# A change to a kernel

A Trainium2 kernel in raw Bass. Each change is traced through the code before it is run; then its result is given, and at the end why.

## The inputs

From the reference program:

~~~python
kernel_name = 'mk_gps_d1_gnn_r8_17e58e'
~~~

The reference program's inputs, by name, type and shape:

~~~text
x: float32 [1250, 512]
src: int32 [21250]
dst: int32 [21250]
edge_weight: float32 [21250]
L0_gnn_Wm: float32 [512, 256]
L0_gnn_bm: float32 [256]
L0_gnn_W1: float32 [512, 128]
L0_gnn_b1: float32 [128]
L0_gnn_gamma: float32 [128]
L0_gnn_beta: float32 [128]
L0_gnn_W2: float32 [128, 512]
L0_gnn_b2: float32 [512]
L0_mix_Wq: float32 [512, 512]
L0_mix_bq: float32 [512]
L0_mix_Wk: float32 [512, 512]
L0_mix_bk: float32 [512]
L0_mix_Wv: float32 [512, 512]
L0_mix_bv: float32 [512]
L0_mix_Wp: float32 [512, 512]
L0_mix_bp: float32 [512]
L0_ffn_Ws: float32 [512, 8]
L0_ffn_bs: float32 [8]
L0_ffn_W1: float32 [8, 512, 256]
L0_ffn_b1: float32 [8, 256]
L0_ffn_W2: float32 [8, 256, 512]
L0_ffn_b2: float32 [8, 512]
~~~

## The kernel

This version passes the check below. Parts that the changes do not touch are left out, as marked.

~~~python
from contextlib import ExitStack
import numpy as np
import concourse.bass as bass
import concourse.mybir as mybir
# ... lines 5 to 10 stand in the diff
X = mybir.AxisListType.X
N, D, NE = 1250, 512, 21250
TP, NT = 125, 10
KD = D // 128
H, DH = 8, 64
MD, GH = D // 2, D // 4
E, F = 8, 256
KF = F // 128
EC = NE // TP
# ... lines 20 to 26 left out
WIN = 250
NW = N // WIN
AW = WIN + 1
NB = NT * NW
GC = 10
# ... lines 32 to 38 stand in the diff
WB0, WBANKS, IDLE_IN, IDLE_OUT = 2, 4, 6, 7
TRASH, SPARE = NB * AW, 4
HALF = 112
CONSTS, CW = {}, 0
for _n, _w in (("ident", 128), ("ones", 128), ("cols", WIN), ("buck", NB), ("chunks", 2), ("trash", 1),
               ("tag", NT), ("prefer", NT * E), ("chunk", NC * E), ("eps", 1)):
# ... lines 45 to 51 stand in the diff
for _n, _w in (("q", D), ("k", D), ("p", D), ("g2", D), ("s", E), ("m", MD)):
    BIAS[_n] = (BW, _w)
    BW += _w
BIAS1, BIAS2 = BIAS["p"][0], BIAS["m"][0]
SMALL, SW = {}, 0
for _n, _w in (("gamma", 1), ("beta", 1), ("g1", 1), ("b1", KF * E), ("ws", KD * E), ("w2g", D)):
    SMALL[_n] = (SW, _w)
    SW += _w
FOLD, FW = {}, 0
for _n, _w in (("wmt", 2 * D), ("w1g", KD * GH), ("bm", 2)):
    FOLD[_n] = (FW, _w)
    FW += _w
REGION = 41184
WN = 3 * D
WP = WN + MD
LOTS = [(2 * i, min(2 * i + 2, NG)) for i in range((NG + 1) // 2)]
def build(nc, x, edge_src, edge_dst, edge_w, consts, halves, biases, small, fold, wqkv, wp, bvt, w1f, w2f, b2f, out):
    with ExitStack() as ctx:
        def sb(name, shape, dt=F32):
# ... lines 71 to 77 stand in the diff
        bia = sb("bia", [128, BW])
        sml = sb("sml", [128, SW])
        rec_all = sb("rec", [128, NT * D])
        rec = rec_all[0:TP, :].rearrange("p (t n) -> p t n", t=NT)
        bv_col = sb("bv_col", [128, KD])
        xn = sb("xn", [TP, 2, D])
        def const(name):
            a, w = CONSTS[name]
            return cst[:, a:a + w]
        def half(name):
            a, w = HALVES[name]
            return hlf[:, a:a + w]
        def bias(name):
# ... lines 91 to 95 left out
        ident, ones = const("ident"), const("ones")
        ones_row, zero_col = half("ones")[0:1, :], half("before")[0:1, 0:1]
        base = (nc.sbuf_usable_end - 4 * REGION) // 32 * 32
        def place(name, col, shape, dt=F32):
            return nc.alloc_sbuf_tensor_at(name, shape, dt, offset=base + 4 * col)
# ... lines 101 to 109 left out
        fld = place("fld", 29656, [128, FW])
        wp_raw = place("wp_raw", 32216, [128, KD, D])
        wp_hi = place("wp_hi", 34264, [128, KD, D], F32R)
        wp_lo = place("wp_lo", 36312, [128, KD, D], F32R)
        qT = place("qT", 0, [128, KD, N])
# ... lines 115 to 121 stand in the diff
        s_hi = place("s_hi", E0 + 5464, [TP, EC], I32)
        d_hi = place("d_hi", E0 + 5640, [TP, EC], I32)
        bucket = place("bucket", E0 + 5816, [TP, EC])
# ... lines 125 to 137 stand in the diff
        upd = place("upd", 27584, [TP, 2, D])
        x2T = place("x2T", 28608, [128, 2, KD, TP])
        w1_sb = [place("w1a", 36568, [128, KD // 2, E * F]), place("w1b", 20480, [128, KD // 2, E * F])]
        w2_hi = place("w2_hi", 0, [128, KF, E * D], F32R)
        w2_raw = place("w2_raw", 8192, [128, KF, E * D])
# ... lines 143 to 160 left out
        top = sb("top", [TP, 4])
# ... lines 162 to 167 left out
        hsum = sb("hsum", [TP, 2, H])
        hrec = sb("hrec", [TP, 2, H])
        ctxd = sb("ctxd", [128, 4, 130])
        rden = sb("rden", [TP, 2, 2, 2])
        counts = sb("counts", [NG + 1, NB], F16)
# ... lines 173 to 179 stand in the diff
        rs = sb("rs", [TP, NT])
        rse = sb("rse", [TP, NT])
        rinv = sb("rinv", [TP, NT])
        valid = sb("valid", [TP, NT])
        oh16 = sb("oh16", [TP, NT, E], F16)
# ... lines 185 to 193 left out
        rc_i = sb("rc_i", [TP, 2, NT], I32)
# ... lines 195 to 197 left out
        banks = ctx.enter_context(nc.psum_tensor("banks", [128, 8, 512], F32))
        bank = [banks[:, i, :] for i in range(8)]
        def pre_at(g):
            return bank[6 if g == 1 else 1][0:TP, 0:GC * NB]
        def ctx_at(k):
            return bank[7][:, k * 129:(k + 1) * 129] if k < 3 else bank[2][:, 0:129]
        def num_at(t, half):
            return bank[((3, 2), (4, 7))[t % 2][half]][0:TP, 0:260].rearrange("p (k n) -> p k n", k=2)
        def turn_at(n):
            return bank[n % 3]
        def hid_at(w):
            return bank[3 + w][:, 0:WIN]
# ... lines 210 to 213 left out
        def piece(a, i):
            half = E * D // 2
            return a[:, i // 2, i % 2 * half:(i % 2 + 1) * half]
# ... lines 217 to 219 left out
        ld_const, ld_half, ld_edge, ld_w, ld_bias, ld_small, ld_fold = (
            sem("ld_const"), sem("ld_half"), sem("ld_edge"), sem("ld_w"), sem("ld_bias"), sem("ld_small"),
            sem("ld_fold"))
        ld_x = [sem("ld_x0"), sem("ld_x1")]
        ld_wp, ld_w1, ld_b2, ld_bias2 = sem("ld_wp"), sem("ld_w1"), sem("ld_b2"), sem("ld_bias2")
        ld_wk = [sem(f"ld_wk{k}") for k in range(KD)]
        ld_w2k = [sem(f"ld_w2k{i}") for i in range(4)]
        ld_rec = [sem(f"ld_rec{r}") for r in range(RING)]
# ... lines 228 to 235 stand in the diff
        pre_ps, pick_ok, lot_ok = sem("pre_ps"), sem("pick_ok"), sem("lot_ok")
        fold_ps, fold_hi, fold_ok, foldb_ok = sem("fold_ps"), sem("fold_hi"), sem("fold_ok"), sem("foldb_ok")
        w_hi_ok, w_lo_ok, xT_lo_ok, wp_hi_ok, wp_lo_ok, aoT_lo_ok = (
            sem("w_hi_ok"), sem("w_lo_ok"), sem("xT_lo_ok"), sem("wp_hi_ok"), sem("wp_lo_ok"), sem("aoT_lo_ok"))
        stat_ok, var_ok, std_ok, xn_ok, xT_ps, xT_ok = (
            sem("stat_ok"), sem("var_ok"), sem("std_ok"), sem("xn_ok"), sem("xT_ps"), sem("xT_ok"))
        q_ps, k_ps, v_ps, m_ps = sem("q_ps"), sem("k_ps"), sem("v_ps"), sem("m_ps")
        q_got, k_got, v_ok, m_ok = sem("q_got"), sem("k_got"), sem("v_ok"), sem("m_ok")
        shifted, exp_ok, soft_ok, qT_ps, qT_ok, ctx_ps, ctx_ok, ctx_ok1, ctxd_zero = (
            sem("shifted"), sem("exp_ok"), sem("soft_ok"), sem("qT_ps"), sem("qT_ok"), sem("ctx_ps"), sem("ctx_ok"),
            sem("ctx_ok1"), sem("ctxd_zero"))
# ... lines 247 to 253 stand in the diff
            sem("hid_ps"), sem("hidc_ok"), sem("hn_ps"), sem("hvar_ok"), sem("hstd_ok"), sem("hn_ok"), sem("hT_ps"),
            sem("hidT_ok"), sem("upd_ps"), sem("upd_ok"), sem("relu_ok"), sem("x1_ok"))
        var2_ok, std2_ok, x2_ok, x2T_ps, x2T_ok, log_ps, log_ok, lexp_ok, oh_ok, rank_ps = (
            sem("var2_ok"), sem("std2_ok"), sem("x2_ok"), sem("x2T_ps"), sem("x2T_ok"), sem("log_ps"),
            sem("log_ok"), sem("lexp_ok"), sem("oh_ok"), sem("rank_ps"))
        fac_ok, fac_st, tab_ok, ctab_ps, id_ok, exp_of = (
            sem("fac_ok"), sem("fac_st"), sem("tab_ok"), sem("ctab_ps"), sem("id_ok"), sem("exp_of"))
        w2_hi_ok, w2_lo_ok, w2_lo_ok0, hT_hi_ok, hT_lo_ok = (
            sem("w2_hi_ok"), sem("w2_lo_ok"), sem("w2_lo_ok0"), sem("hT_hi_ok"), sem("hT_lo_ok"))
        xs_ok, xsT_ps, xsT_ok, h_ps, h_ok, hc_ps, gelu_ok, y_ps, y_ok, o_ok = (
            sem("xs_ok"), sem("xsT_ps"), sem("xsT_ok"), sem("h_ps"), sem("h_ok"), sem("hc_ps"), sem("gelu_ok"),
            sem("y_ps"), sem("y_ok"), sem("o_ok"))
        v_step = sem("v_step")
        lot_of = [next(i for i, (a, b) in enumerate(LOTS) if a <= g < b) for g in range(NG)]
# ... lines 268 to 270 left out
        def ctx_copies(copy, h):
            s = slice(64 * h, 64 * h + 64)
            got = bank[7][s, 0:387].rearrange("p (k n) -> p k n", k=3)
            copy(ctxd[s, 0:3, s], got[:, :, s])
            copy(ctxd[s, 0:3, 128 + h], got[:, :, 128])
# ... lines 276 to 279 left out
        def _(sp):
            def edges(v):
                return v.rearrange("(p c) -> p c", p=TP)
            split(sp, lambda a, b: src_i[a:b], lambda a, b: edges(edge_src)[a:b], ld_edge)
            split(sp, lambda a, b: dst_i[a:b], lambda a, b: edges(edge_dst)[a:b], ld_edge)
            split(sp, lambda a, b: wraw[a:b], lambda a, b: edges(edge_w)[a:b], ld_w)
            sp.dma_start(cst[:, :], consts).then_inc(ld_const, 16)
# ... lines 287 to 293 stand in the diff
                split(sp, lambda a, b: rec[a:b, t0:t0 + 5, :], lambda a, b: xv[a:b, t0:t0 + 5, :], ld_x[h])
            sp.dma_start(fld[:, :], fold).then_inc(ld_fold, 16)
            for k in range(KD):
                sp.dma_start(w_raw[:, k, :], wqkv[:, k, :]).then_inc(ld_wk[k], 16)
            sp.dma_start(bia[:, 0:BIAS1], biases[0:BIAS1].partition_broadcast(128)).then_inc(ld_bias, 16)
            sp.dma_start(wp_raw[:, :, :], wp).then_inc(ld_wp, 16)
            sp.dma_start(bv_col[:, :], bvt).then_inc(ld_wp, 16)
            sp.dma_start(bia[:, BIAS1:BIAS2], biases[BIAS1:BIAS2].partition_broadcast(128)).then_inc(ld_bias2, 16)
            sp.dma_start(sml[:, :], small).then_inc(ld_small, 16)
            sp.wait_ge(mix_ps, NT)
            sp.wait_ge(slot_st, 16 * EC)
            sp.dma_start(got[:, :, :], slots.rearrange("(p c) k -> p c k", p=128)).then_inc(ld_got, 16)
            sp.dma_start(w1_sb[0][:, :, :], w1f[:, 0:KD // 2, :]).then_inc(ld_w1, 16)
            sp.wait_ge(hid_ps, NW)
            for i in range(4):
                sp.dma_start(piece(w2_raw, i), piece(w2f, i)).then_inc(ld_w2k[i], 16)
            sp.dma_start(w1_sb[1][:, :, :], w1f[:, KD // 2:KD, :]).then_inc(ld_w1, 16)
            sp.dma_start(b2_sb[:, :], b2f.partition_broadcast(128)).then_inc(ld_b2, 16)
            for t in range(NT):
                sp.wait_ge(x1_ok, t + 1)
                split(sp, lambda a, b: x1_rows[t * TP + a:t * TP + b, 0:D], lambda a, b: rec[a:b, t, :], x1_st)
            sp.wait_ge(fac_ok, 1)
            sp.dma_start(x1_rows.rearrange("(t p) n -> p t n", p=TP)[:, :, D:W_ROW],
                         factors[:, :, :]).then_inc(fac_st, 16)
# ... lines 318 to 325 stand in the diff
                for c in range(g * GC, (g + 1) * GC):
                    pool.indirect_dma_start(slots, bass.IndirectOffsetOnAxis(ap=row_i[:, c:c + 1], axis=0),
                                            record[:, c, :], None).then_inc(slot_st, 16)
            pool.wait_ge(bp_ok, NT)
            for t in range(NT):
# ... lines 331 to 333 left out
            pool.tensor_tensor(piece(w2_lo, 0), piece(w2_raw, 0), piece(w2_hi, 0), ALU.subtract).then_inc(w2_lo_ok0, 1)
# ... lines 335 to 337 left out
            def gather(c):
                if c >= RING:
                    pool.wait_ge(o_ok, c - RING + 1)
                pool.indirect_dma_start(rec_c[:, c % RING, :], None, x1_rows,
                                        bass.IndirectOffsetOnAxis(ap=get_i[:, c:c + 1], axis=0)
# ... lines 343 to 345 left out
            for c in range(NC):
                pool.wait_ge(o_ok, c + 1)
                pool.indirect_dma_start(out, bass.IndirectOffsetOnAxis(ap=out_i[:, c:c + 1], axis=0),
# ... lines 349 to 355 left out
        def _(pe):
            pe.wait_ge(ld_const, 16)
            pe.wait_ge(ld_half, 16)
            pe.wait_ge(top_col, 1)
            pe.transpose(bank[3][0:1, 0:TP], top[:, 0:1], ident[0:TP, 0:TP]).then_inc(top_row, 1)
            for g in range(NG):
                pe.wait_ge(hot_ok, g // 4 + 1 if g < 16 else 4)
                a = NG - 1 - g
                mm = pe.matmul(bank[2][0:NG + 1, 0:GC * NB], half("strip")[0:TP, a:a + NG + 1],
                               hot[:, g * GC:(g + 1) * GC, :].rearrange("p c b -> p (c b)"),
                               start=(g == 0), stop=(g == NG - 1))
            mm.then_inc(count_ps, 1)
            pe.wait_ge(top_val, 1)
            pe.matmul(bank[4][0:TP, 0:1], ones[0:1, 0:TP], top[0:1, 2:3], start=True, stop=True).then_inc(top_bc, 1)
            pe.wait_ge(count_ok, 1)
            pe.matmul(bank[3][0:TP, 256:256 + NB], half("ones")[0:NG + 1, :], counts[:, :],
                      start=True, stop=True).then_inc(total_ps, 1)
            def prefix(g):
# ... lines 374 to 377 left out
                pe.matmul(p3, half("before")[0:TP, :], hg, start=True, stop=False, skip_group_check=True)
                for s in range(1, GC):
                    pe.matmul(p3[:, s:GC, :], half("ones")[0:TP, :], hg[:, 0:GC - s, :], start=False, stop=False,
                              skip_group_check=True)
                if g == 0:
                    pe.wait_ge(first_ok, 1)
                pe.matmul(p3, half("upto")[0:NG + 1, g:g + 1].to_broadcast([NG + 1, TP]),
                          counts[:, :].unsqueeze(1).to_broadcast([NG + 1, GC, NB]), start=False, stop=True,
                          skip_group_check=True).then_inc(pre_ps, 1)
# ... lines 387 to 389 left out
            for m in range(KD):
                for k in range(2):
                    mm = pe.matmul(bank[(5, 7)[m // 2]][:, m % 2 * MD:(m % 2 + 1) * MD].rearrange("p (a n) -> p a n", a=2),
                                   wmt[:, k, m * 128:(m + 1) * 128], w1g[:, :, k, :],
                                   start=(k == 0 and m % 2 == 0), stop=(k == 1), skip_group_check=True)
            mm.then_inc(fold_ps, 1)
            pe.wait_ge(top_sb, 1)
# ... lines 397 to 442 left out
            def context(t):
# ... lines 444 to 453 left out
                for k in range(KD):
                    kk = k_sb[:, r, k * 128:(k + 1) * 128]
                    first, last = t == 0 and k == 0, t == NT - 1
                    mm = pe.matmul(ctx_at(k), kk, v_sb[:, r, k, :], start=first or (t == 0 and k == 3), stop=last,
                                   skip_group_check=True)
# ... lines 459 to 468 left out
            def bias_row(k):
                return pe.matmul(bank[6][0:TP, :], bv_col[:, k:k + 1].to_broadcast([128, TP]), wp_raw[:, k, :],
# ... lines 471 to 494 left out
            def mix_out(t):
# ... lines 496 to 499 left out
                if t == 0:
                    pe.wait_ge(wp_hi_ok, 1)
                    pe.wait_ge(wp_lo_ok, KD)
                    pe.wait_ge(pick_ok, NG)
# ... lines 504 to 521 left out
            for c in range(NCH):
                i = c % BATCH
                if i == 0:
                    h, o = c // HALF, c % HALF
                    n = min(BATCH, NCH - c)
                    pe.load(at[0:n], at_i[h:h + 1, o:o + n])
                    pe.load(at[BATCH:BATCH + n], at_i[2 + h:3 + h, o:o + n])
                b_in = pe.snap(at[i], min_val=WB0, max_val=WB0 + WBANKS - 1)
                b_new = pe.snap(at[BATCH + i], min_val=WB0, max_val=IDLE_IN)
                if c >= WBANKS:
                    pe.wait_ge(win_ok, c - WBANKS + 1)
# ... lines 533 to 540 stand in the diff
                if n >= 3:
                    m = n - 3
                    pe.wait_ge(turn_a if m % 2 == 0 else turn_v, m // 2 + 1)
                for j in range(lo, hi):
                    mm = pe.transpose(turn_at(n)[0:TP, (j - lo) * TP:(j - lo + 1) * TP],
                                      adjw[:, t, j // 2, j % 2 * TP:(j % 2 + 1) * TP], ident[0:TP, 0:TP])
                mm.then_inc(turn_ps, 1)
            def inward(t):
                for w in range(NW):
                    pe.matmul(hid_at(w), msg[:, t, GH:MD], adjw[:, t, w, 0:WIN], start=(t == 0),
                              stop=False, skip_group_check=True)
            pe.wait_ge(mix_ok, NT)
            pe.wait_ge(win_ok, NCH)
# ... lines 554 to 559 left out
            def outward(w, half_):
                for j in range(5 * half_, 5 * half_ + 5):
                    mm = pe.matmul(hid_at(w), msg[:, j, 0:GH], adjT[:, j, w * WIN:(w + 1) * WIN], start=False,
                                   stop=(j == NT - 1), skip_group_check=True)
# ... lines 564 to 593 left out
            def route(t):
                pe.wait_ge(x2T_ok, t + 1)
                pe.wait_ge(hidT_ok, min(t // 2 + 3, NW))
                for k in range(KD):
                    mm = pe.matmul(bank[1][0:TP, 256 + t * E:256 + (t + 1) * E], x2T[:, t % 2, k, :], ws[:, k, :],
                                   start=(k == 0), stop=(k == KD - 1), skip_group_check=True)
# ... lines 600 to 640 left out
            def up(c):
# ... lines 642 to 645 left out
                for k in range(KD):
                    mm = pe.matmul(bank[1][:, 0:F], xsT[:, c % 2, k, :], w1_sb[k // 2][:, k % 2, bass.ds(e * F, F)],
# ... lines 648 to 657 left out
            def down(c, e):
# ... lines 659 to 665 left out
                split_product(bank[3 + c % 2][:, :],
                              [((hT_hi[:, c % 2, f, :], hT_lo[:, c % 2, f, :]),
                                (w2_hi[:, f, bass.ds(e * D, D)], w2_lo[:, f, bass.ds(e * D, D)]))
# ... lines 669 to 682 left out
        def _(dve):
            steps = [0]
            def own_step(ins):
                ins.then_inc(v_step, 1)
                steps[0] += 1
                dve.wait_ge(v_step, steps[0])
            dve.wait_ge(ld_edge, 64)
            dve.tensor_scalar(s_hi[:, :], src_i[:, :], float(DIV), None, ALU.mult)
            own_step(dve.tensor_scalar(d_hi[:, :], dst_i[:, :], float(DIV), None, ALU.mult))
            dve.tensor_scalar(s_hi[:, :], s_hi[:, :], 17, None, ALU.logical_shift_right)
            own_step(dve.tensor_scalar(d_hi[:, :], d_hi[:, :], 18, None, ALU.logical_shift_right))
            dve.scalar_tensor_tensor(bucket[:, :], s_hi[:, :], float(NW), d_hi[:, :], ALU.mult, ALU.add)
            dve.scalar_tensor_tensor(record[:, :, 0], s_hi[:, :], -float(TP), src_i[:, :], ALU.mult, ALU.add)
            dve.scalar_tensor_tensor(record[:, :, 1], d_hi[:, :], -float(WIN), dst_i[:, :], ALU.mult, ALU.add)
# ... lines 697 to 703 stand in the diff
                dve.tensor_tensor(hot[:, a:b, :], const("buck")[0:TP, :].unsqueeze(1).to_broadcast([TP, b - a, NB]),
                                  bucket[:, a:b].unsqueeze(2).to_broadcast([TP, b - a, NB]),
                                  ALU.is_equal).then_inc(hot_ok, 1)
                if i == 0:
                    dve.wait_ge(top_row, 1)
                    own_step(dve.tensor_reduce(top[0:1, 1:2], bank[3][0:1, 0:TP], X, ALU.max))
                    dve.tensor_scalar(top[0:1, 2:3], top[0:1, 1:2], 0.0, -1.0, ALU.max, ALU.mult).then_inc(top_val, 1)
            dve.wait_ge(count_ps, 1)
            with nc.allow_low_precision(reason="whole numbers up to GC * TP, exact in float16"):
                dve.tensor_reduce(counts[:, :], bank[2][0:NG + 1, 0:GC * NB].rearrange("p (c b) -> p b c", c=GC), X,
                                  ALU.add).then_inc(count_ok, 1)
            dve.memset(prs[:, 2, :], 0.0)
            dve.wait_ge(top_bc, 1)
            dve.tensor_copy(top[:, 3:4], bank[4][0:TP, 0:1]).then_inc(top_sb, 1)
            dve.wait_ge(total_ps, 1)
            own_step(dve.tensor_scalar(pr_i[:, 0, :], bank[3][0:TP, 256:256 + NB], float(CH - 1), None, ALU.add))
# ... lines 720 to 723 left out
            own_step(dve.tensor_tensor(prs[0:1, 2, :], prs[0:1, 1, :], prs[0:1, 0, :], ALU.subtract))
            dve.tensor_scalar(counts[0:1, :], prs[0:1, 2, :], float(CH), None, ALU.mult).then_inc(first_ok, 1)
            def pick(g):
                dve.wait_ge(pre_ps, g + 1)
                own_step(dve.tensor_tensor(picked[:, :, :], pre_at(g).rearrange("p (c b) -> p c b", c=GC),
                                           hot[:, g * GC:(g + 1) * GC, :], ALU.mult))
                with nc.allow_low_precision(reason="whole numbers below SLOTS, one of them not zero"):
                    dve.tensor_reduce(slot_i[:, g * GC:(g + 1) * GC], picked[:, :, :], X, ALU.add).then_inc(pick_ok, 1)
                dve.wait_ge(pick_ok, g + 1)
            def finish_lot(i):
# ... lines 734 to 737 left out
                own_step(dve.tensor_scalar(bucket[:, a:b], s_hi[:, a:b], -float(SLOTS - 1), None, ALU.mult))
                dve.scalar_tensor_tensor(row_i[:, a:b], slot_i[:, a:b], float(NCH), bucket[:, a:b], ALU.mult,
                                         ALU.add).then_inc(lot_ok, 1)
            dve.wait_ge(slot_zero, 16)
# ... lines 742 to 744 left out
            ends = prs[:, 1:2, :].to_broadcast([TP, 2, NB])
            chunks = const("chunks")[0:TP, :].unsqueeze(2).to_broadcast([TP, 2, NB])
            dve.tensor_scalar(some[:, :], prs[:, 0, :], 0.0, None, ALU.is_gt)
            dve.tensor_tensor(of_b[:, 0, :, :], ends, chunks, ALU.is_le)
            dve.tensor_tensor(of_b[:, 2, :, :], ends, chunks, ALU.is_equal)
            own_step(dve.scalar_tensor_tensor(of_b[:, 3, :, :], ends, -1.0, chunks, ALU.add, ALU.is_equal))
            own_step(dve.tensor_tensor(of_b[:, 1, :, :], of_b[:, 0, :, :],
                                       some[:, :].unsqueeze(1).to_broadcast([TP, 2, NB]), ALU.mult))
            own_step(dve.tensor_reduce(of_c[:, 0:4, :], of_b[:, :, :, :], X, ALU.add))
            dve.tensor_copy(bank_i[:, 0, :], of_c[:, 1, :])
            dve.tensor_scalar(of_c[:, 4, :], of_c[:, 0, :], float(NB - 1), float(AW), ALU.min, ALU.mult)
            own_step(dve.tensor_scalar(of_c[:, 2:4, :], of_c[:, 2:4, :], 1.0, None, ALU.min))
            dve.tensor_copy(of_c[0:1, 2, 0:1], ones[0:1, 0:1])
            own_step(dve.tensor_scalar(bank_i[:, 1, :], bank_i[:, 0, :], WBANKS - 1, None, ALU.bitwise_and))
            own_step(dve.tensor_scalar(of_c[:, 0, :], bank_i[:, 1, :], float(WB0), None, ALU.add))
            dve.scalar_tensor_tensor(of_b[:, 0, 0, 0:2], of_c[:, 0, :], -float(IDLE_IN), of_c[:, 2, :], ALU.add, ALU.mult)
            dve.scalar_tensor_tensor(of_b[:, 0, 0, 2:4], of_c[:, 0, :], -float(IDLE_OUT), of_c[:, 3, :], ALU.add, ALU.mult)
            own_step(dve.scalar_tensor_tensor(of_b[:, 0, 0, 4:6], of_c[:, 4, :], const("trash")[0:TP, :], of_c[:, 3, :],
                                              ALU.subtract, ALU.mult))
            dve.tensor_scalar(of_c[:, 1, :], of_b[:, 0, 0, 0:2], float(IDLE_IN), None, ALU.add)
            dve.tensor_scalar(of_c[:, 2, :], of_b[:, 0, 0, 2:4], float(IDLE_OUT), None, ALU.add)
            own_step(dve.tensor_scalar(of_c[:, 3, :], of_b[:, 0, 0, 4:6], const("trash")[0:TP, :], None, ALU.add))
# ... lines 767 to 780 left out
            dve.tensor_copy(bias("m"), bank[4][0:TP, 0:MD]).then_inc(foldb_ok, 1)
            dve.wait_ge(own_ps, 1)
            dve.tensor_copy(at_i[:, 0:TP], bank[3][0:8, 0:TP]).then_inc(at_ok, 1)
            for k in range(KD):
                dve.wait_ge(w_hi_ok, k + 1)
                dve.tensor_tensor(w_lo[:, k, 0:WN], w_raw[:, k, :], w_hi[:, k, 0:WN], ALU.subtract).then_inc(w_lo_ok, 1)
            for i in range(2):
                dve.wait_ge(fold_hi, i + 1)
                dve.tensor_tensor(w_lo[:, 2 * i:2 * i + 2, WN:WP], bank[(5, 7)[i]][:, :].rearrange("p (k n) -> p k n", k=2),
                                  w_hi[:, 2 * i:2 * i + 2, WN:WP], ALU.subtract).then_inc(fold_ok, 1)
            dve.wait_ge(std_ok, 1)
            own_step(dve.reciprocal(rstd[:, :], std[:, :]))
            def norm(t):
                if t >= 2:
                    dve.wait_ge(xT_ps, t - 1)
                dve.tensor_scalar(xn[:, t % 2, :], rec[:, t, 0:D], mv[:, t, 0:1], rstd[:, t:t + 1],
                                  ALU.subtract, ALU.mult).then_inc(xn_ok, 1)
            def xT_split(t):
                dve.wait_ge(xT_ok, t + 1)
                dve.tensor_tensor(xT_lo[:, t % 2, :, :], bank[0][:, 0:KD * TP].rearrange("p (k n) -> p k n", k=KD),
                                  xT_hi[:, t % 2, :, :], ALU.subtract).then_inc(xT_lo_ok, 1)
# ... lines 802 to 808 left out
            for t in range(NT):
# ... lines 810 to 813 left out
                def shift(i, b, a, ps, got_):
                    dve.wait_ge(ps, t + 1)
                    dve.tensor_tensor(a, bank[3 + i][0:TP, :], bias(b), ALU.add).then_inc(got_, 1)
                    dve.wait_ge(got_, t + 1)
                    own_step(dve.tensor_reduce(hmax[:, i, :], heads[i], X, ALU.max))
                    dve.tensor_tensor(heads[i], heads[i], hmax[:, i, :].unsqueeze(2).to_broadcast([TP, H, DH]),
                                      ALU.subtract).then_inc(shifted, 1)
                g = 2 * t + 2
                if g < NG:
# ... lines 823 to 825 left out
                if g + 1 < NG:
                    pick(g + 1)
                if g < NG:
# ... lines 829 to 834 left out
                dve.tensor_tensor(msg[:, t, :], bank[6][0:TP, 0:MD], bias("m"), ALU.add).then_inc(m_ok, 1)
                dve.wait_ge(exp_ok, 2 * t + 2)
                own_step(dve.reciprocal(hrec[:, :, :], hsum[:, :, :]))
                for i in range(2):
                    last = dve.tensor_tensor(heads[i], heads[i], hrec[:, i, :].unsqueeze(2).to_broadcast([TP, H, DH]),
                                             ALU.mult)
                last.then_inc(soft_ok, 1)
            dve.wait_ge(wp_hi_ok, 1)
            for k in range(KD):
                dve.tensor_tensor(wp_lo[:, k, :], wp_raw[:, k, :], wp_hi[:, k, :], ALU.subtract).then_inc(wp_lo_ok, 1)
            dve.wait_ge(ctx_ps, NT)
            ctx_copies(dve.tensor_copy, 0).then_inc(ctx_ok, 1)
            def aoT_split(t):
                dve.wait_ge(aoT_ok, t + 1)
                dve.tensor_tensor(xT_lo[:, t % 2, :, :], bank[5 + t % 2][:, 0:KD * TP].rearrange("p (k n) -> p k n", k=KD),
                                  xT_hi[:, t % 2, :, :], ALU.subtract).then_inc(aoT_lo_ok, 1)
            def attend(t):
# ... lines 852 to 854 left out
                for hf in range(2):
                    last = dve.reciprocal(rden[:, hf, :, :], num_at(t, hf)[:, :, 128:130])
                own_step(last)
                for hf in range(2):
                    last = dve.tensor_tensor(
                        ao[:, t % 2, hf * 256:(hf + 1) * 256].rearrange("p (k h d) -> p k h d", k=2, h=2),
                        num_at(t, hf)[:, :, 0:128].rearrange("p k (h d) -> p k h d", h=2),
                        rden[:, hf, :, :].unsqueeze(3).to_broadcast([TP, 2, 2, DH]), ALU.mult)
                last.then_inc(num_used, 1)
# ... lines 864 to 868 left out
            for t in range(NT):
                attend(t)
                if t == 0:
                    dve.wait_ge(row_ps, 1)
                    dve.wait_ge(ld_bias2, 16)
                    dve.tensor_tensor(bias("p"), bias("p"), bank[6][0:TP, :], ALU.add).then_inc(row_ok, 1)
# ... lines 875 to 881 left out
            dve.memset(adj[:, :], 0.0).then_inc(adj_zero, 1)
            mix_add(NT - 2)
            mix_add(NT - 1)
            dve.memset(d_hot[:, :, WIN:AW], 1.0)
            for t in range(NT):
# ... lines 887 to 898 stand in the diff
            own_step(dve.tensor_scalar(rse[:, :], rs[:, :], 1e-6, None, ALU.add))
            own_step(dve.reciprocal(rinv[:, :], rse[:, :]))
            dve.engine_nop().then_inc(rinv_ok, 1)
            def turn_copy(n):
                t, part_ = n // 3, n % 3
# ... lines 904 to 908 left out
            def scale_adj(t):
                a = adjw[:, t, :, 0:WIN]
                dve.tensor_scalar(a, a, rinv[:, t:t + 1], None, ALU.mult).then_inc(odd_ok, 1)
# ... lines 912 to 918 left out
            def hid_var(w):
                dve.wait_ge(hn_ps, w + 1)
                for i in range(2):
                    last = dve.bn_stats(stat[:, 2 * w + i, :], bank[0][0:TP, i * GH:(i + 1) * GH])
                own_step(last)
                for i in range(2):
                    last = dve.bn_aggr(mv[:, 2 * w + i, :], stat[:, 2 * w + i, :])
                last.then_inc(hvar_ok, 1)
            def hid_norm(w):
# ... lines 928 to 931 left out
                for i in range(2):
                    t = 2 * w + i
                    last = dve.tensor_scalar(hid[:, w % 2, i, :], bank[0][0:TP, i * GH:(i + 1) * GH], mv[:, t, 0:1],
                                             rstd[:, t:t + 1], ALU.subtract, ALU.mult)
                last.then_inc(hn_ok, 1)
            def upd_bias(t):
# ... lines 938 to 940 left out
                dve.tensor_tensor(upd[:, t % 2, :], upd_at(t), bias("g2"), ALU.add).then_inc(upd_ok, 1)
            def x1_norm(t):
# ... lines 943 to 948 left out
                dve.tensor_scalar(xn[:, t % 2, :], rec[:, t, :], mv[:, t, 0:1], None, ALU.subtract).then_inc(x2_ok, 1)
# ... lines 950 to 965 left out
            own_step(dve.scalar_tensor_tensor(factors[:, :, 2], mv[:, :, 0], -1.0, rstd[:, :], ALU.mult, ALU.mult))
# ... lines 967 to 980 left out
            dve.tensor_tensor(oh16[:, :, :], prefer, over_e(best[:, :]), ALU.is_equal).then_inc(oh_ok, 1)
            dve.tensor_tensor(oh[:, :, :], prefer, over_e(best[:, :]), ALU.is_equal)
# ... lines 983 to 991 left out
            own_step(dve.tensor_tensor(cnt[:, 3, :], cnt[:, 1, :], cnt[:, 0, :], ALU.subtract))
            own_step(dve.tensor_scalar(cnt[:, 3, :], cnt[:, 3, :], float(CH), None, ALU.mult))
            own_step(dve.tensor_tensor(eq[:, :, :], bank[7][0:TP, 0:NT * E].rearrange("p (t e) -> p t e", t=NT),
                                       cnt[:, 3:4, :].to_broadcast([TP, NT, E]), ALU.add))
            own_step(dve.tensor_tensor(eq[:, :, :], eq[:, :, :], oh[:, :, :], ALU.mult))
# ... lines 997 to 1001 left out
            dve.tensor_tensor(row_hot[:, :, :], const("cols")[0:TP, 0:CH].unsqueeze(1).to_broadcast([TP, NT, CH]),
                              posf[:, 0, :].unsqueeze(2).to_broadcast([TP, NT, CH]), ALU.is_equal)
            own_step(dve.tensor_tensor(chunk_hot[:, :, :], const("cols")[0:TP, 0:NC].unsqueeze(1).to_broadcast([TP, NT, NC]),
                                       posf[:, 1, :].unsqueeze(2).to_broadcast([TP, NT, NC]), ALU.is_equal))
            dve.tensor_tensor(chunk_tag[:, :, :], chunk_hot[:, :, :],
                              const("tag")[0:TP, :].unsqueeze(2).to_broadcast([TP, NT, NC]), ALU.mult).then_inc(tab_ok, 1)
            own_step(dve.tensor_tensor(own[:, :, :], cnt[0:1, 1:2, :].to_broadcast([1, NC, E]),
                                       const("chunk")[0:1, :].rearrange("p (c e) -> p c e", c=NC), ALU.is_le))
# ... lines 1010 to 1012 left out
            own_step(dve.tensor_scalar(idf[:, :], bank[6][:, 0:NC], -1.0, float(PADID), ALU.mult, ALU.add))
# ... lines 1014 to 1020 left out
            def finish(c):
                e = dve.value_load(own_i[0:1, c:c + 1], min_val=0, max_val=E - 1)
                dve.wait_ge(y_ps, c + 1)
                dve.tensor_tensor(y_sb[:, c % 2, :], bank[3 + c % 2][:, :], b2_sb[:, bass.ds(e * D, D)],
# ... lines 1025 to 1028 left out
                dve.scalar_tensor_tensor(o_sb[:, c % 2, :], y_sb[:, c % 2, :],
                                         rec_c[:, c % RING, R_P:R_P + 1], rec_c[:, c % RING, 0:D], ALU.mult, ALU.add).then_inc(o_ok, 1)
            def hT_split(c):
                dve.wait_ge(hT_hi_ok, c + 1)
                dve.tensor_tensor(hT_lo[:, c % 2, :, :], hT[:, c % 2, :, :], hT_hi[:, c % 2, :, :],
                                  ALU.subtract).then_inc(hT_lo_ok, 1)
            for i in range(1, 4):
                dve.wait_ge(w2_hi_ok, i + 1)
                dve.tensor_tensor(piece(w2_lo, i), piece(w2_raw, i), piece(w2_hi, i),
                                  ALU.subtract).then_inc(w2_lo_ok, 1)
# ... lines 1039 to 1043 left out
                if c + 1 < NC:
                    h_copy(c + 1)
                dve.wait_ge(ld_rec[c % RING], 16 * (c // RING + 1))
                finish(c)
        @block.scalar
# ... lines 1049 to 1055 stand in the diff
            act.wait_ge(fold_ps, 1)
            for i in range(2):
                act.activation(w_hi[:, 2 * i:2 * i + 2, WN:WP], bank[(5, 7)[i]][:, :].rearrange("p (k n) -> p k n", k=2),
                               ACT.Copy).then_inc(fold_hi, 1)
            act.wait_ge(var_ok, NT)
            act.activation(std[:, :], mv[:, :, 1], ACT.Sqrt, bias=const("eps")[0:TP, :]).then_inc(std_ok, 1)
            def x_copy(t):
# ... lines 1063 to 1065 left out
                act.activation(xT_hi[:, t % 2, :, :],
                               bank[0][:, 0:KD * TP].rearrange("p (k n) -> p k n", k=KD), ACT.Copy).then_inc(xT_ok, 1)
            def q_copy(t):
# ... lines 1069 to 1071 left out
                act.activation(qT[:, :, t * TP:(t + 1) * TP],
                               bank[0][:, 0:KD * TP].rearrange("p (k n) -> p k n", k=KD), ACT.Copy).then_inc(qT_ok, 1)
            x_copy(0)
            for t in range(NT):
                if t + 1 < NT:
                    x_copy(t + 1)
                for i, a in enumerate((q_sb[:, t, :], k_sb[:, t % 2, :])):
                    act.wait_ge(shifted, 2 * t + i + 1)
                    for h in range(H):
                        ah = a[:, h * DH:(h + 1) * DH]
                        last = act.activation(ah, ah, ACT.Exp, accum_out=hsum[:, i, h:h + 1])
                    last.then_inc(exp_ok, 1)
                if t == NT - 2:
                    act.wait_ge(ld_wp, 32)
                    act.wait_ge(pick_ok, NG)
                    act.activation(wp_hi[:, :, :], wp_raw[:, :, :], ACT.Copy).then_inc(wp_hi_ok, 1)
# ... lines 1088 to 1090 left out
                act.activation(v_sb[:, t % 2, :, 0:128], bank[5][0:TP, :].rearrange("p (k n) -> p k n", k=KD),
                               ACT.Copy).then_inc(v_ok, 1)
# ... lines 1093 to 1097 left out
            ctx_copies(lambda dst, src: act.activation(dst, src, ACT.Copy), 1).then_inc(ctx_ok1, 1)
            act.wait_ge(m_ps, NT)
            for t in range(NT):
                act.wait_ge(aoT_ps, t + 1)
                if t >= 2:
                    act.wait_ge(mix_ps, t - 1)
                act.activation(xT_hi[:, t % 2, :, :],
                               bank[5 + t % 2][:, 0:KD * TP].rearrange("p (k n) -> p k n", k=KD),
                               ACT.Copy).then_inc(aoT_ok, 1)
# ... lines 1107 to 1112 stand in the diff
                if i == 0:
                    h, o = c // HALF, c % HALF
                    n = min(BATCH, NCH - c)
                    act.load(at[0:n], at_i[4 + h:5 + h, o:o + n])
                    act.load(at[BATCH:BATCH + n], at_i[6 + h:7 + h, o:o + n])
                b_out = act.snap(at[i], min_val=WB0, max_val=IDLE_OUT)
                w = act.snap(at[BATCH + i], min_val=0, max_val=TRASH + (SPARE - 1) * AW)
                act.wait_ge(chunk_ps, c + 1)
                if c >= SPARE:
                    act.wait_ge(win_ok, c - SPARE + 1)
                act.activation(adj[:, bass.ds(w, AW)].unsqueeze(1), banks[0:TP, bass.ds(b_out, 1), 0:AW], ACT.Copy
                               ).then_inc(win_ok, 1)
            def scale_adj(t):
                a = adjw[:, t, :, 0:WIN]
                act.activation(a, a, ACT.Copy, scale=rinv[:, t:t + 1]).then_inc(even_ok, 1)
            def turn_copy(n):
# ... lines 1129 to 1131 left out
                act.activation(adjT[:, lo:hi, t * TP:(t + 1) * TP],
                               turn_at(n)[0:TP, 0:(hi - lo) * TP].rearrange("p (j n) -> p j n", j=hi - lo),
                               ACT.Copy).then_inc(turn_a, 1)
# ... lines 1135 to 1143 left out
            def hid_copy(w):
# ... lines 1145 to 1147 left out
                act.activation(hidc[:, w % 2, :], hid_at(w), ACT.Identity, bias=little("g1")).then_inc(hidc_ok, 1)
            def hid_std(w):
                act.wait_ge(hvar_ok, w + 1)
                act.activation(std[:, 2 * w:2 * w + 2], mv[:, 2 * w:2 * w + 2, 1], ACT.Sqrt,
                               bias=const("eps")[0:TP, :]).then_inc(hstd_ok, 1)
            def hid_relu(w):
# ... lines 1154 to 1156 left out
                act.activation(hidT[:, w % 2, :], bank[1][:, 0:WIN], ACT.Relu, bias=little("beta"),
# ... lines 1158 to 1161 left out
            def x2_copy(t):
# ... lines 1163 to 1165 left out
                act.activation(x2T[:, t % 2, :, :],
                               x2_at(t)[:, 0:KD * TP].rearrange("p (k n) -> p k n", k=KD), ACT.Copy).then_inc(x2T_ok, 1)
            def w2_high(i):
                act.wait_ge(ld_w2k[i], 16)
                act.activation(piece(w2_hi, i), piece(w2_raw, i), ACT.Copy).then_inc(w2_hi_ok, 1)
# ... lines 1171 to 1183 left out
            act.activation(std[:, :], mv[:, :, 1], ACT.Sqrt, bias=const("eps")[0:TP, :]).then_inc(std2_ok, 1)
            w2_high(0)
            act.wait_ge(log_ok, 1)
            act.activation(logit[:, :, :], logit[:, :, :], ACT.Exp).then_inc(lexp_ok, 1)
            def xs_norm(c):
# ... lines 1189 to 1191 left out
                act.activation(xs[:, c % 2, :], rec_c[:, c % RING, 0:D], ACT.Identity, bias=rec_c[:, c % RING, R_NM:R_NM + 1],
                               scale=rec_c[:, c % RING, R_RS:R_RS + 1]).then_inc(xs_ok, 1)
            def xs_copy(c):
# ... lines 1195 to 1197 left out
                act.activation(xsT[:, c % 2, :, :], bank[7 * (c % 2)][:, :].rearrange("p (k n) -> p k n", k=KD),
                               ACT.Copy).then_inc(xsT_ok, 1)
            def gelu(c):
# ... lines 1201 to 1204 left out
                for f in range(KF):
                    b1 = little("b1").rearrange("p (f e) -> p f e", f=KF)
                    act.activation(hT[:, c % 2, f, :], bank[2][:, f * CH:(f + 1) * CH], ACT.Gelu,
                                   bias=b1[:, f, bass.ds(e, 1)]).then_inc(gelu_ok, 1)
                act.wait_ge(gelu_ok, 2 * c + 2)
                act.activation(hT_hi[:, c % 2, :, :], hT[:, c % 2, :, :], ACT.Copy).then_inc(hT_hi_ok, 1)
            for i in range(1, 4):
                w2_high(i)
            act.activation(std[:, 0:1], const("eps")[0:TP, :], ACT.Gelu)
# ... lines 1214 to 1225 left out
def constants():
    c = np.zeros((128, CW), np.float32)
    p = np.arange(128)
    def put(name, v):
        a, w = CONSTS[name]
        c[:, a:a + w] = v
    put("ident", np.eye(128))
    put("ones", 1.0)
    put("cols", np.arange(WIN)[None, :])
    put("buck", np.arange(NB)[None, :])
    put("chunks", p[:, None] + HALF * np.arange(2)[None, :])
    put("trash", TRASH + p[:, None] % SPARE * AW)
    put("tag", PADID - (np.arange(NT)[None, :] * TP + p[:, None]))
    put("prefer", np.tile(E - np.arange(E), NT)[None, :])
    put("chunk", np.repeat(np.arange(NC), E)[None, :])
    put("eps", LN_EPS)
    return c
def half_constants():
    c = np.zeros((128, HW), np.float16)
    p = np.arange(128)
    def put(name, v):
        a, w = HALVES[name]
# ... lines 1248 to 1253 stand in the diff
def kernel(x, src, dst, edge_weight, L0_gnn_Wm, L0_gnn_bm, L0_gnn_W1, L0_gnn_b1, L0_gnn_gamma, L0_gnn_beta,
           L0_gnn_W2, L0_gnn_b2, L0_mix_Wq, L0_mix_bq, L0_mix_Wk, L0_mix_bk, L0_mix_Wv, L0_mix_bv, L0_mix_Wp,
           L0_mix_bp, L0_ffn_Ws, L0_ffn_bs, L0_ffn_W1, L0_ffn_b1, L0_ffn_W2, L0_ffn_b2):
    import concourse.bacc as bacc
    from concourse.bass_utils import run_bass_kernel_spmd
    def arr(a):
        return np.asarray(a)
    def rows_first(w):
        return arr(w).reshape(-1, 128, w.shape[-1]).transpose(1, 0, 2)
    wqkv = np.concatenate([rows_first(arr(w).T) for w in (L0_mix_Wq, L0_mix_Wk, L0_mix_Wv)], axis=2)
    biases = np.concatenate([arr(b) for b in (L0_mix_bq, L0_mix_bk, L0_mix_bp, L0_gnn_b2, L0_ffn_bs)])
    small = np.concatenate([
# ... lines 1266 to 1268 left out
    fold = np.concatenate([rows_first(arr(L0_gnn_Wm).T).reshape(128, -1), rows_first(L0_gnn_W1).reshape(128, -1),
# ... lines 1270 to 1278 left out
    arrays = {k: np.ascontiguousarray(v) for k, v in arrays.items()}
    nc = bacc.Bacc("TRN2", target_bir_lowering=False, num_devices=1)
    args = {k: nc.dram_tensor(f"in_{k}", v.shape, mybir.dt.from_np(v.dtype), kind="ExternalInput").ap()
            for k, v in arrays.items()}
    out = nc.dram_tensor("out", (N, D), F32, kind="ExternalOutput").ap()
# ... lines 1284 to 1286 left out
~~~

## The check

Each version is built for the chip and then run in the instruction-level simulator with its race detector on. The run must end, and the outputs must be finite and agree with the reference within bounds. A version can fail by a data race, a semaphore race, a deadlock, NaN or inf, wrong values, a read of memory that it has not written, or a refusal by the build. The simulator fills memory that was never written with NaN and refuses most reads of bytes that still belong to an earlier tile.

## Change 1, to the kernel above

~~~diff
--- before.py
+++ after.py
@@ -5,6 +5,7 @@
 F32 = mybir.dt.float32
 I32 = mybir.dt.int32
 F16 = mybir.dt.float16
+BF16 = mybir.dt.bfloat16
 F32R = mybir.dt.float32r
 ALU = mybir.AluOpType
 ACT = mybir.ActivationFunctionType
@@ -32,7 +33,9 @@
 NG = EC // GC
 NCH = (NE + NB * (CH - 1)) // CH
 SLOTS = NCH * CH
-RW = 4
+RW = 8
+WT = 3
+GOT0 = 16
 DIV = 1049
 BATCH = 16
 RB = 6
@@ -45,7 +48,7 @@
     CONSTS[_n] = (CW, _w)
     CW += _w
 HALVES, HW = {}, 0
-for _n, _w in (("ones", TP), ("before", TP), ("strip", 2 * (NG + 1)), ("upto", NG)):
+for _n, _w in (("ones", TP), ("before", TP), ("cols", WIN), ("strip", 2 * (NG + 1)), ("upto", NG)):
     HALVES[_n] = (HW, _w)
     HW += _w
 BIAS, BW = {}, 0
@@ -71,7 +74,7 @@
             return ctx.enter_context(nc.sbuf_tensor(name, shape, dt))
         def sem(name):
             return ctx.enter_context(nc.semaphore(name))
-        slots = nc.dram_tensor("slots", [SLOTS, RW], F32).ap()
+        slots = nc.dram_tensor("slots", [SLOTS, RW], BF16).ap()
         x1_rows = nc.dram_tensor("x1_rows", [N, W_ROW], F32).ap()
         cst = sb("cst", [128, CW])
         hlf = sb("hlf", [128, HW], F16)
@@ -115,7 +118,7 @@
         ao = k_sb
         E0 = 34264
         hot = place("hot", E0, [TP, EC, NB], F16)
-        record = place("record", E0 + 4256, [TP, EC, RW])
+        record = place("record", E0 + 4256, [TP, EC, RW], BF16)
         src_i = place("src_i", E0 + 4936, [TP, EC], I32)
         dst_i = place("dst_i", E0 + 5112, [TP, EC], I32)
         wraw = place("wraw", E0 + 5288, [TP, EC])
@@ -125,13 +128,15 @@
         slot_i = place("slot_i", E0 + 5992, [TP, EC], I32)
         row_i = place("row_i", E0 + 6168, [TP, EC], I32)
         picked = place("picked", E0 + 6344, [TP, GC, NB])
-        zeros = place("zeros", E0 + 6344, [128, 172])
+        of_b = place("of_b", E0 + 6344, [TP, 4, 2, NB])
+        zeros = place("zeros", E0 + 6344, [128, 344], BF16)
         adj = place("adj", 0, [TP, (NB + SPARE) * AW])
         adjw = adj[:, 0:NB * AW].rearrange("p (t w n) -> p t w n", t=NT, w=NW)
         adjT = place("adjT", 13560, [TP, NT, N])
-        got = place("got", 32216, [128, NCH, RW])
-        s_hot = place("s_hot", 33272, [128, RB, 126])
-        d_hot = place("d_hot", 34032, [128, RB, 252])
+        got = place("got", 32216, [128, NCH, RW], BF16)
+        s_hot = place("s_hot", 33088, [128, RB, WT, 126], BF16)
+        d_hot = place("d_hot", 34224, [128, RB, 252], BF16)
+        rec_f = place("rec_f", 34984, [128, NCH, 2 + WT])
         hidc = place("hidc", 26064, [128, 2, WIN])
         hid = place("hid", 26568, [TP, 2, 2, GH])
         hidT = place("hidT", 27080, [128, 2, WIN])
@@ -173,7 +178,6 @@
         pr_i = sb("pr_i", [TP, 2, NB], I32)
         prs = sb("prs", [TP, 3, NB])
         some = sb("some", [TP, NB])
-        of_b = sb("of_b", [TP, 4, 2, NB])
         of_c = sb("of_c", [TP, 5, 2])
         bank_i = sb("bank_i", [TP, 2, 2], I32)
         at_i = sb("at_i", [8, 128], I32)
@@ -228,8 +232,9 @@
         ld_got = sem("ld_got")
         slot_zero, slot_st, x1_st = sem("slot_zero"), sem("slot_st"), sem("x1_st")
         out_st = [sem("out_st0"), sem("out_st1")]
-        zeros_set, top_col, top_row, top_val, top_bc, top_sb, w_exp = (
-            sem("zeros_set"), sem("top_col"), sem("top_row"), sem("top_val"), sem("top_bc"), sem("top_sb"), sem("w_exp"))
+        zeros_set, top_col, top_row, top_val, top_bc, top_sb, w_exp, w_high, w_rest = (
+            sem("zeros_set"), sem("top_col"), sem("top_row"), sem("top_val"), sem("top_bc"), sem("top_sb"), sem("w_exp"),
+            sem("w_high"), sem("w_rest"))
         hot_ok, count_ps, count_ok, total_ps, first_ok, own_ok, own_ps, at_ok = (
             sem("hot_ok"), sem("count_ps"), sem("count_ok"), sem("total_ps"), sem("first_ok"), sem("own_ok"),
             sem("own_ps"), sem("at_ok"))
@@ -247,7 +252,8 @@
         row_ps, row_ok, bp_ok = sem("row_ps"), sem("row_ok"), sem("bp_ok")
         num_ps, num_used, ao_ok, aoT_ps, aoT_ok, mix_ps, mix_ok = (
             sem("num_ps"), sem("num_used"), sem("ao_ok"), sem("aoT_ps"), sem("aoT_ok"), sem("mix_ps"), sem("mix_ok"))
-        adj_zero, chunk_ok, chunk_ps, win_ok = sem("adj_zero"), sem("chunk_ok"), sem("chunk_ps"), sem("win_ok")
+        adj_zero, rec_ok, chunk_ok, chunk_ps, win_ok = (
+            sem("adj_zero"), sem("rec_ok"), sem("chunk_ok"), sem("chunk_ps"), sem("win_ok"))
         rinv_ok, even_ok, odd_ok, turn_ps, turn_a, turn_v = (
             sem("rinv_ok"), sem("even_ok"), sem("odd_ok"), sem("turn_ps"), sem("turn_a"), sem("turn_v"))
         hid_ps, hidc_ok, hn_ps, hvar_ok, hstd_ok, hn_ok, hT_ps, hidT_ok, upd_ps, upd_ok, relu_ok, x1_ok = (
@@ -287,7 +293,7 @@
             sp.dma_start(hlf[:, :], halves).then_inc(ld_half, 16)
             sp.wait_ge(zeros_set, 1)
             slots_v = slots.rearrange("(p a n) k -> p a (n k)", p=128, a=5)
-            sp.dma_start(slots_v, zeros[:, :].unsqueeze(1).to_broadcast([128, 5, 172])).then_inc(slot_zero, 16)
+            sp.dma_start(slots_v, zeros[:, :].unsqueeze(1).to_broadcast([128, 5, 344])).then_inc(slot_zero, 16)
             xv = x.rearrange("(t p) d -> p t d", p=TP)
             for h in range(2):
                 t0 = 5 * h
@@ -318,8 +324,12 @@
         @block.gpsimd
         def _(pool):
             pool.memset(zeros[:, :], 0.0).then_inc(zeros_set, 1)
+            pool.wait_ge(w_high, 1)
+            pool.tensor_tensor(wraw[:, :], wraw[:, :], record[:, :, 2], ALU.subtract).then_inc(w_rest, 1)
+            pool.wait_ge(w_high, 2)
+            pool.tensor_tensor(record[:, :, 4], wraw[:, :], record[:, :, 3], ALU.subtract).then_inc(w_rest, 1)
             pool.wait_ge(slot_zero, 16)
-            pool.wait_ge(w_exp, 1)
+            pool.wait_ge(w_rest, 2)
             for g in range(NG):
                 if g == 0 or lot_of[g] != lot_of[g - 1]:
                     pool.wait_ge(lot_ok, lot_of[g] + 1)
@@ -533,8 +543,10 @@
                 pe.matmul(banks[0:TP, bass.ds(b_new, 1), AW + 1:AW + 2], ones_row, zero_col, start=True, stop=False,
                           skip_group_check=True)
                 pe.wait_ge(chunk_ok, c + 1)
-                pe.matmul(banks[0:TP, bass.ds(b_in, 1), 0:AW], s_hot[:, c % RB, 0:TP], d_hot[:, c % RB, 0:AW],
-                          start=False, stop=True, skip_group_check=True).then_inc(chunk_ps, 1)
+                for i in range(WT):
+                    mm = pe.matmul(banks[0:TP, bass.ds(b_in, 1), 0:AW], s_hot[:, c % RB, i, 0:TP],
+                                   d_hot[:, c % RB, 0:AW], start=False, stop=(i == WT - 1), skip_group_check=True)
+                mm.then_inc(chunk_ps, 1)
             def adj_turn(t, part_):
                 n = 3 * t + part_
                 lo, hi = (0, 4, 8)[part_], (4, 8, 10)[part_]
@@ -697,7 +709,7 @@
             dve.wait_ge(ld_w, 32)
             own_step(dve.tensor_reduce(top[:, 0:1], wraw[:, :], X, ALU.max))
             dve.engine_nop().then_inc(top_col, 1)
-            dve.memset(record[:, :, 3], 0.0)
+            dve.memset(record[:, :, 2 + WT:RW], 0.0)
             dve.wait_ge(ld_const, 16)
             for i in range(4):
                 a, b = 4 * GC * i, (4 * GC * (i + 1) if i < 3 else EC)
@@ -887,12 +899,17 @@
                 dve.wait_ge(mix_ok, t + 1)
                 dve.tensor_tensor(rec[:, t, :], rec[:, t, :], bias("p"), ALU.add).then_inc(bp_ok, 1)
             dve.wait_ge(ld_got, 16)
+            own_step(dve.tensor_copy(rec_f[:, 0:GOT0, :], got[:, 0:GOT0, 0:2 + WT]))
             for c in range(NCH):
+                if c == GOT0:
+                    dve.wait_ge(rec_ok, 1)
                 if c >= RB:
                     dve.wait_ge(chunk_ps, c - RB + 1)
-                dve.tensor_scalar(d_hot[:, c % RB, 0:WIN], const("cols"), got[:, c, 1:2], None, ALU.is_equal)
-                dve.tensor_scalar(s_hot[:, c % RB, 0:TP], const("cols")[:, 0:TP], got[:, c, 0:1], got[:, c, 2:3],
-                                  ALU.is_equal, ALU.mult).then_inc(chunk_ok, 1)
+                dve.tensor_scalar(d_hot[:, c % RB, 0:WIN], half("cols"), rec_f[:, c, 1:2], None, ALU.is_equal)
+                for i in range(WT):
+                    last = dve.tensor_scalar(s_hot[:, c % RB, i, 0:TP], half("cols")[:, 0:TP], rec_f[:, c, 0:1],
+                                             rec_f[:, c, 2 + i:3 + i], ALU.is_equal, ALU.mult)
+                last.then_inc(chunk_ok, 1)
             dve.wait_ge(win_ok, NCH)
             own_step(dve.tensor_reduce(rs[:, :], adjw[:, :, :, WIN], X, ALU.add))
             dve.tensor_scalar(valid[:, :], rs[:, :], 0.0, None, ALU.is_gt)
@@ -1049,7 +1066,11 @@
         def _(act):
             act.wait_ge(ld_w, 32)
             act.wait_ge(top_sb, 1)
-            act.activation(record[:, :, 2], wraw[:, :], ACT.Exp, bias=top[:, 3:4]).then_inc(w_exp, 1)
+            act.activation(wraw[:, :], wraw[:, :], ACT.Exp, bias=top[:, 3:4]).then_inc(w_exp, 1)
+            act.wait_ge(w_exp, 1)
+            act.activation(record[:, :, 2], wraw[:, :], ACT.Copy).then_inc(w_high, 1)
+            act.wait_ge(w_rest, 1)
+            act.activation(record[:, :, 3], wraw[:, :], ACT.Copy).then_inc(w_high, 1)
             for k in range(KD):
                 act.wait_ge(ld_wk[k], 16)
                 act.activation(w_hi[:, k, 0:WN], w_raw[:, k, :], ACT.Copy).then_inc(w_hi_ok, 1)
@@ -1107,6 +1128,8 @@
             act.wait_ge(at_ok, 1)
             act.wait_ge(adj_zero, 1)
             act.wait_ge(mix_ok, NT)
+            act.wait_ge(ld_got, 16)
+            act.activation(rec_f[:, GOT0:NCH, :], got[:, GOT0:NCH, 0:2 + WT], ACT.Copy).then_inc(rec_ok, 1)
             at = [act.alloc_register(f"act_at{i}") for i in range(2 * BATCH)]
             for c in range(NCH):
                 i = c % BATCH
@@ -1248,6 +1271,7 @@
         c[:, a:a + w] = v
     put("ones", 1.0)
     put("before", p[:, None] < np.arange(TP)[None, :])
+    put("cols", np.arange(WIN)[None, :])
     put("strip", np.arange(2 * (NG + 1))[None, :] == NG)
     put("upto", p[:, None] <= np.arange(NG)[None, :])
     return c
~~~

### Trace

1. The diff, in order.
- BF16 is defined. RW goes 4 to 8; WT=3 and GOT0=16 are new.
- HALVES gains "cols" (WIN=250).
- `slots`, `record`, `got`, `zeros`, `s_hot` and `d_hot` become BF16. `s_hot` gains a WT axis and `rec_f` is new at 34984.
- `of_b` moves onto the bytes of `picked` and `zeros`.
- `w_high`, `w_rest` and `rec_ok` are new semaphores.
- SP's zero DMA uses 344 elements.
- Pool gains two subtracts and waits `w_rest` instead of `w_exp`.
- PE issues three matmuls per chunk.
- DVE clears record columns 5 to 7, copies 16 chunks into `rec_f`, and builds three `s_hot` planes.
- ACT does exp in place, two bf16 copies, and the remaining `rec_f` copy.
- `half_constants` fills "cols".

2. Sizes. EC=170, NB=50, NG=17. The layout fits NCH=215 with CH=128: (21250+50·127)/128 = 215, SLOTS=27520. `slots_v` has n = 27520/640 = 43, and 43·8 = 344, matching `zeros`. A row is still 16 bytes. In 4-byte columns:
- `record`: 170·8·2/4 = 680, so E0+4256 to 4936, where `src_i` begins.
- `got`: 860, so 32216 to 33076, below 33088.
- `s_hot`: 6·3·126·2/4 = 1134, so 33088 to 34222, below 34224.
- `d_hot`: 756, so 34224 to 34980, below 34984.
- `rec_f`: 215·5 = 1075, so 34984 to 36059, below `w1a` at 36568.

No new tile touches its neighbour. Outside the region, `hlf` grows by 500 bytes while `of_b` gives back 1600, so the space falls.

3. Does `of_b` collide with `zeros` or `picked`? It takes 400 columns of the 500 of `picked`. `zeros` is last read by the slot_zero DMA, and `dve.wait_ge(slot_zero, 16)` precedes the `of_b` code. `picked` is written and read only on DVE in `pick`, which ends with `dve.wait_ge(pick_ok, g + 1)`, so its reads are over before `of_b` is written. In the other direction, the last printed `of_b` reads are the three `tensor_scalar` lines ending in an `own_step`; a later `pick` writes after that wait. Lines 767 to 780 are not shown; what goes to `at_i` has eight rows that match `of_c[:, 0:4, :]` (b_in, b_new, b_out, w), so PE is not seen to read `of_b`. On the printed lines this aliasing is ordered.

4. The weight split. DVE reads `wraw` in `tensor_reduce(top[:, 0:1], ...)` under `own_step`, before `top_col`. ACT's in-place exp waits `top_sb`, which DVE raises afterwards, so the write follows the read. ACT then waits `w_exp` 1 itself, since queue order is no completion, and copies to record column 2 (`w_high` 1). Pool waits 1 and subtracts in place (`w_rest` 1). ACT waits that and copies column 3 (`w_high` 2). Pool waits 2 and writes column 4 (`w_rest` 2). Every hand-over of `wraw` has a wait on a completed instruction, and each Q7 core stays on its own partitions. Each semaphore has one incrementing engine, whose second increment follows the other's wait, so no wait can be met by the wrong increment.

5. Can that chain stall? Pool raises `zeros_set` before waiting `w_high`, so SP's slot_zero goes out. DVE's route to `top_sb` waits PE's `top_row`, `count_ps` and `top_bc`, and loads; none needs Pool's scatter. ACT opened with the same `top_sb` wait before. There is no cycle.

6. Does the scatter see a full record? Columns 0, 1 and 5 to 7 come from DVE ahead of `lot_ok`, with `own_step` waits between; 2 to 4 are covered by `w_rest` 2 (ACT's two copies precede Pool's second subtract). All eight columns are written. Local src ≤124 and dst ≤249 are exact in bf16. Untouched slots stay zero from the DMA, so padding carries weight 0.

7. `half("cols")` on DVE: who orders the load? DVE has no printed wait on `ld_half`. PE executes `pe.wait_ge(ld_half, 16)` before the transpose that raises `top_row`, and DVE executes `dve.wait_ge(top_row, 1)` long before the chunk loop. The order is transitive. `put("cols", ...)` fills all 128 rows; 0 to 249 is exact in fp16. The "before" and "ones" slices are found by name, so the shifted offsets of "strip" and "upto" follow.

8. `rec_f` and `got`. SP loads `got` after `mix_ps` NT and `slot_st` 16·170, so PE is done with the wp planes underneath. DVE waits `ld_got`, copies chunks 0 to 15, and `own_step` removes the stale pointer-scalar hazard the Trainium skill states on its VectorE page. ACT waits `ld_got` and writes 16 to 214 with `rec_ok`; DVE waits it at c==16. The two writes are disjoint, and 16+199 = 215. ACT's copy precedes its chunk loop and needs only `at_ok`, `adj_zero` and `mix_ok`, all raised before DVE's loop, so DVE at c=16 cannot be waiting on a blocked ACT. The `d_hot` column-250 memset follows `mix_add(NT - 1)`, whose wait is not printed, but the `mix_ok` increments it feeds name the same PE work; its new range lies inside the old 34032 to 35544.

9. Chunk loop. At c=0, `s_hot[:, 0, 0..2]` and `d_hot[:, 0]` are written, and the last `tensor_scalar` raises `chunk_ok` 1. PE waits it, runs three matmuls, and only the third raises `chunk_ps`. At c=6 DVE waits `chunk_ps` 1 before reusing slot 0; matmuls complete in program order, so all three have read. At c=214, slot 4, DVE waits 209. PE's inner `for i in range(WT)` shadows `i = c % BATCH`, but `b_in` and `b_new` are snapped before it and `i` is reset at the next trip, so nothing is lost.

10. Accumulation. The idle-column matmul with start=True clears the whole bank's bits, as the Trainium skill says on the PSUM page. The first plane overwrites, planes two and three add, and later chunks of a bucket add. The output is 251 fp32 columns, within one bank. ACT reads only after `chunk_ps`, and that count still covers all PE writes of the chunk.

11. Values and legality. hi+mid+lo of 8 bits each recovers the fp32 weight; (equal)·plane is exact in bf16, and the sum is fp32. Both operands of each of the three plane matmuls are bf16. Both pointer scalars in one `tensor_scalar` are fp32 from `rec_f`. Pool touches SBUF only; the indirect DMA moves bf16 to bf16 with no cast. Starts are multiples of the element size.

12. No fault stands. The riskiest access is `rec_f` filled by two engines over old wp_hi bytes, closed by `ld_got` behind `mix_ps` NT and by `dve.wait_ge(rec_ok, 1)`. What remains open is the unprinted placements near 35544 to 36059 and lines 767 to 780. The forecast is a pass.

Verdict before the run: it passes the check (chance of passing: 87 in 100).

### Result

The version passed the check. It also gave the right result on a Trainium2 chip.

## Why change 1 passed

A near version failed with a data race:

~~~text
RaceCondition: Single-core race (core 0)
WRITE(rc_i) without proper synchronization with prior op READ(w2_hi_88) which is Pool instruction #189, but this WRITE is only synchronized with Pool instructions through #188.
Prior Instruction I-727 :  PL TensorTensor wait:S[w2_hi_ok]>=1 out=[dt.float32r@w2_lo_90_set:[[8192, 128], [1, 2048]]] in=[dt.float32@w2_raw_89_set:[[8192, 128], [1, 2048]], dt.float32r@w2_hi_88_set:[[8192, 128], [1, 2048]]] op=AluOpType.subtract  update:S[w2_lo_ok0]++1
[cut]
~~~

From that version to this one:

~~~diff
--- before.py
+++ after.py
@@ -129,4 +129,5 @@
         row_i = place("row_i", E0 + 6168, [TP, EC], I32)
         picked = place("picked", E0 + 6344, [TP, GC, NB])
+        of_b = place("of_b", E0 + 6344, [TP, 4, 2, NB])
         zeros = place("zeros", E0 + 6344, [128, 344], BF16)
         adj = place("adj", 0, [TP, (NB + SPARE) * AW])
@@ -178,5 +179,4 @@
         prs = sb("prs", [TP, 3, NB])
         some = sb("some", [TP, NB])
-        of_b = sb("of_b", [TP, 4, 2, NB])
         of_c = sb("of_c", [TP, 5, 2])
         bank_i = sb("bank_i", [TP, 2, 2], I32)
~~~

The version holds because a private tile was moved into the shared region. Tiles made with `sb` are allocated separately. Tiles made with `place` sit at fixed offsets from `base`, with `w2_hi` at column 0.

The new "cols" constant adds 250·2 = 500 bytes per partition to `hlf`. `of_b` takes 4·2·50·4 = 1600 bytes. As `place("of_b", E0 + 6344, ...)` those bytes leave the private part, so it ends about 1100 bytes smaller than in the kernel before the change.

The near version keeps `sb("of_b", ...)` and so grows by about 500. Its message pairs a write of `rc_i`, an `sb` tile declared after `of_b`, with Pool's read of `w2_hi`. This write and this read of two `sb` and `place` tiles with different names can race only if their bytes overlap, so the private tiles had run past `base`. The build did not refuse that; the race detector reported it. The full sum of `sb` tiles is not printed.

The rule comes from the code and the message: `base` is computed from the end of SBUF and `REGION`, not from the tiles below it.

The move is safe in time as well. `of_b` shares bytes with `zeros`, `picked` and the end of `w1a`: `dve.wait_ge(slot_zero, 16)` stands before its first write, `pick` ends with `dve.wait_ge(pick_ok, g + 1)`, and SP loads `w1a` behind `sp.wait_ge(slot_st, 16 * EC)`.

The trace in hindsight. The forecast was right. Step 2 decided it: "`hlf` grows by 500 bytes while `of_b` gives back 1600", a net fall of about 1100 outside the region. Step 3 supplied the ordering of the shared bytes. Step 12 ranked `rec_f` as riskiest, whereas the near version failed over the `of_b` lines.

Step 8 is false in "needs only `at_ok`, `adj_zero` and `mix_ok`": `act.wait_ge(ld_got, 16)` also stands before the copy. DVE passes the same wait ahead of its loop, so the conclusion stands.

Step 3 rested partly on the unseen lines 767 to 780, step 8 on the unprinted wait in `mix_add`. The pass settles, for the simulator, the doubt about placements near 35544 to 36059.

To carry over. When a change enlarges a separately allocated tile in a kernel that also places tiles at fixed offsets from a computed base, add up the bytes that grow and shrink below that base; an overrun here built and showed only as a race between two unrelated names.
